# A change to a kernel

A Trainium2 kernel in raw Bass. Each change is traced through the code before it is run; then its result is given, and at the end why.

## The inputs

From the reference program:

~~~python
kernel_name = 'mk_gps_d1_gnn_r8_88e38e'
~~~

The reference program's inputs, by name, type and shape:

~~~text
x: float32 [6250, 256]
src: int32 [200000]
dst: int32 [200000]
L0_gnn_W1: float32 [256, 128]
L0_gnn_b1: float32 [128]
L0_gnn_W2: float32 [128, 1]
L0_gnn_b2: float32 [1]
L0_mix_kln_weight: float32 [8, 1, 32]
L0_mix_kln_bias: float32 [8, 1, 32]
L0_mix_vln_weight: float32 [8, 1, 32]
L0_mix_vln_bias: float32 [8, 1, 32]
L0_ffn_router_w1: float32 [256, 128]
L0_ffn_router_b1: float32 [128]
L0_ffn_router_w2: float32 [128, 6]
L0_ffn_router_b2: float32 [6]
L0_ffn_expert_w1: float32 [6, 256, 256]
L0_ffn_expert_b1: float32 [6, 256]
L0_ffn_expert_w2: float32 [6, 256, 256]
L0_ffn_expert_b2: float32 [6, 256]
L0_ffn_expert_w3: float32 [6, 256, 256]
L0_ffn_expert_b3: float32 [6, 256]
~~~

## The kernel

This version passes the check below. Parts that the changes do not touch are left out, as marked.

~~~python
from contextlib import ExitStack
import numpy as np
import concourse.bass as bass
from concourse import mybir
ALU = mybir.AluOpType
ACT = mybir.ActivationFunctionType
AX = mybir.AxisListType
F32 = mybir.dt.float32
I32 = mybir.dt.int32
U32 = mybir.dt.uint32
P = 128
NODES, DIM = 6250, 256
EDGES = 200000
HID = 128
HEADS = 8
HEAD_DIM = DIM // HEADS
EXPERTS = 6
HALVES = DIM // P
LN_EPS = 1e-5
HEAD_EPS = 1e-5
BLOCKS = -(-NODES // P)
LAST_ROWS = NODES - (BLOCKS - 1) * P
ROW = DIM + 1
LEVELS = 18
# ... lines 25 to 30 stand in the diff
DST_MASK = 2**DST_BITS - 1
BLOCK_SHIFT = DST_BITS + 7
KEY_BASE = 0x38000000
PAD_KEY = float(np.array([KEY_BASE | (BLOCKS * P) << DST_BITS], np.int32).view(np.float32)[0])
CHUNKS = -(-EDGES // P)
GROUP = 11
GROUPS_PER_BLOCK = 3
STEPS_PER_BLOCK = GROUP * GROUPS_PER_BLOCK
STEPS = STEPS_PER_BLOCK * BLOCKS
assert STEPS >= CHUNKS + BLOCKS - 1
# ... lines 41 to 57 left out
    return level not in (TURNED, LEVELS - 1, LEVELS)
# ... lines 59 to 73 left out
def gps_layer(nc, a, out, y_table):
    with ExitStack() as ctx:
        def sb(name, shape, dt=F32):
            return ctx.enter_context(nc.sbuf_tensor(name, shape, dt))
        def sem(name):
            return ctx.enter_context(nc.semaphore(name))
        base = sb("base", [P, BLOCKS, DIM])
# ... lines 81 to 98 left out
        gathered = gath_mem[:, 0:GROUP * ROW].rearrange("p (s n) -> p s n", s=GROUP)
        onehot = sort_mem[:, :].rearrange("p (s n) -> p s n", s=STEPS_PER_BLOCK)
        used = [0]
        def early(n):
            at = used[0]
            used[0] += n
            assert used[0] <= (BLOCKS + 1) * ROW
            return acc_mem[:, at:at + n]
        def slots(t, n=2):
            return t.rearrange("p (s n) -> p s n", s=n)
        xnT = feat_mem[:, :].rearrange("p (h n) -> p h n", h=HALVES)
# ... lines 110 to 121 stand in the diff
        late = [0]
        def after(n):
            at = late[0]
            late[0] += n
            assert late[0] <= HALVES * BLOCKS * P
            return feat_mem[:, at:at + n]
        w1, w2, w3 = (after(EXPERTS * HALVES * DIM).rearrange("p (e h n) -> p e h n", e=EXPERTS, h=HALVES) for _ in range(3))
        x2, xn2, y_acc = after(DIM), after(DIM), after(DIM)
        next_T, this_T = (after(DIM).rearrange("p (h n) -> p h n", h=HALVES) for _ in range(2))
# ... lines 131 to 133 left out
        ident, lane, centre, ones, same_head = (sb(n, [P, P]) for n in ("ident", "lane", "centre", "ones", "same_head"))
        kv = sb("kv", [P, HALVES, P])
        gnn_w1, router_w1 = sb("gnn_w1", [P, HALVES, HID]), sb("router_w1", [P, HALVES, HID])
        gnn_w2, gnn_b1, gnn_b2, router_b1 = (sb(n, [P, 1]) for n in ("gnn_w2", "gnn_b1", "gnn_b2", "router_b1"))
# ... lines 138 to 142 left out
        bound = sb("bound", [P, BLOCKS + 1], I32)
        below = sb("below", [P, 2, BLOCKS + 1])
        cut = acc_mem[:, used[0]:used[0] + (BLOCKS + 1) * (COLS // P)].rearrange("p (b c) -> p b c", b=BLOCKS + 1)
        used[0] += (BLOCKS + 1) * (COLS // P)
        assert used[0] <= (BLOCKS + 1) * ROW
        counts = sb("counts", [BLOCKS, 8])
        chunk_w, neg_block, acc_w = (sb(n, [BLOCKS, P]) for n in ("chunk_w", "neg_block", "acc_w"))
        upto = sb("upto", [BLOCKS, BLOCKS])
        edge_no = sb("edge_no", [P, STEP_TILES])
        last_block, step_limit, late_block = (sb(n, [BLOCKS, 1]) for n in ("last_block", "step_limit", "late_block"))
        late_flag = sb("late_flag", [1, 1], I32)
# ... lines 154 to 160 stand in the diff
        top_f, top_w = sb("top_f", [P, 2]), sb("top_w", [P, 4])
        gate_1, gate_2, gates = (sb(n, [P, EXPERTS]) for n in ("gate_1", "gate_2", "gates"))
        turned = ctx.enter_context(nc.psum_tensor("turned", [P, COLS], F32))
        front = ctx.enter_context(nc.psum_tensor("front", [P, COLS], F32))
        def bank(i):
# ... lines 166 to 176 stand in the diff
        ps_late = turned[0:1, STEPS:STEPS + 1]
        ps_h1, ps_h2 = (bank(n)[:, 0:DIM].rearrange("p (h n) -> p h n", h=HALVES) for n in range(2))
        ps_y = bank(3)[:, 0:DIM]
        ps_x2T = bank(2)[:, 0:DIM].rearrange("p (h n) -> p h n", h=HALVES)
        ps_b3 = bank(2)[:, 0:DIM]
        ps_router = bank(2)[:, DIM:DIM + P]
        ps_l = bank(2)[:, DIM:DIM + EXPERTS]
# ... lines 184 to 192 stand in the diff
            late_ready ffn_step ffn_pass x2_var x2_std x2_norm x2T_ps x2T_ready router_ps router_ready logits_ps logit_max_ready
            exp_ready top_diff_ready top_exp_ready gates_ready gatesT_ps gatesT_ready b3_ps this_ready y_begun
            h1_ps h1_ready h2_ps h2_ready ey_ps ey_added row_stored""".split()
        S = {name: sem(name) for name in names}
# ... lines 197 to 213 stand in the diff
            return t[:, half * HALF:(half + 1) * HALF]
        block = ctx.enter_context(nc.Block())
        @block.sync
        def _(sp):
            sp.dma_start(src_in[0:LOAD_ROWS, :], a["src"].rearrange("(p c) -> p c", p=LOAD_ROWS)).then_inc(S["edges_loaded"], 16)
            sp.dma_start(dst_in[0:LOAD_ROWS, :], a["dst"].rearrange("(p c) -> p c", p=LOAD_ROWS)).then_inc(S["edges_loaded"], 16)
            sp.dma_start(base[:, 0:FULL, :], a["x"][0:FULL * P, :].rearrange("(b p) d -> p b d", p=P)).then_inc(S["x_loaded"], 16)
            sp.wait_ge(S["x_zeroed"], 1)
            sp.dma_start(base[0:LAST_ROWS, FULL, :], a["x"][FULL * P:NODES, :]).then_inc(S["x_loaded"], 16)
            sp.dma_start(gnn_w1[:, :, :], a["L0_gnn_W1"].rearrange("(h p) n -> p h n", p=P)).then_inc(S["small_loaded"], 16)
            sp.dma_start(gnn_b1[:, :], a["L0_gnn_b1"].rearrange("(p o) -> p o", o=1)).then_inc(S["small_loaded"], 16)
# ... lines 225 to 228 left out
            sp.dma_start(router_w2[:, :], a["L0_ffn_router_w2"]).then_inc(S["small_loaded"], 16)
            sp.dma_start(router_b2[:, :], a["L0_ffn_router_b2"].rearrange("(o e) -> o e", o=1)).then_inc(S["small_loaded"], 16)
            sp.dma_start(b3[:, :], a["L0_ffn_expert_b3"]).then_inc(S["small_loaded"], 16)
            with nc.allow_non_contiguous_dma(reason="biases and head weights with the feature on the partition, once"):
                for bias, name in ((b1, "L0_ffn_expert_b1"), (b2, "L0_ffn_expert_b2")):
                    for h in range(HALVES):
                        sp.dma_start(bias[:, :, h], a[name][:, h * P:(h + 1) * P].rearrange("e p -> p e")).then_inc(S["small_loaded"], 16)
                for t, name in ((k_col_w, "kln_weight"), (k_col_b, "kln_bias")):
                    for h in range(HALVES):
                        rows = a["L0_mix_" + name].rearrange("g o c -> (g o c)")[h * P:(h + 1) * P]
                        sp.dma_start(t[:, h:h + 1], rows.rearrange("(p o) -> p o", o=1)).then_inc(S["ln_loaded"], 16)
# ... lines 240 to 252 stand in the diff
            def store_all(first):
                with sp.Fori(0, FULL) as b:
                    sp.wait_ge(S["ey_added"], 1 + EXPERTS * (first + b + 1))
                    sp.dma_start(out[bass.ds(b * P, P), :], y_acc).then_inc(S["row_stored"], 16)
                sp.wait_ge(S["ey_added"], 1 + EXPERTS * (first + BLOCKS))
                sp.dma_start(out[FULL * P:NODES, :], y_acc[0:LAST_ROWS, :]).then_inc(S["row_stored"], 16)
                sp.wait_ge(S["row_stored"], 1 + 16 * (first + BLOCKS))
            store_all(0)
            with sp.If(sp.value_load(late_flag[:, :], min_val=0, max_val=1)):
                store_all(BLOCKS)
        @block.gpsimd
        def _(pool):
# ... lines 265 to 267 left out
            nc.gpsimd.memset(ident[:, :], 0.0).then_inc(S["pool_step"], 1)
# ... lines 269 to 271 left out
            nc.gpsimd.iota(step_limit[:, :], pattern=[[0, 1]], base=STEPS_PER_BLOCK + NORM_AT + 1, channel_multiplier=STEPS_PER_BLOCK,
                           allow_small_or_imprecise_dtypes=True).then_inc(S["pool_step"], 1)
            nc.gpsimd.memset(dst_ahead[:, STEPS:TABLE].bitcast(F32), 0.0).then_inc(S["consts"], 1)
            nc.gpsimd.memset(rel_ahead[:, STEPS:TABLE], 0.0).then_inc(S["consts"], 1)
            nc.gpsimd.memset(ln_eps[:, :], LN_EPS).then_inc(S["consts"], 1)
            nc.gpsimd.memset(ones[:, :], 1.0).then_inc(S["consts"], 1)
            nc.gpsimd.memset(neg_block[:, :], -float(P)).then_inc(S["consts"], 1)
# ... lines 279 to 287 stand in the diff
            nc.gpsimd.iota(edge_no[:, :], pattern=[[P, STEP_TILES]], base=0, channel_multiplier=1,
# ... lines 289 to 295 stand in the diff
                                    pattern=[[1, BLOCKS]], channel_multiplier=-1).then_inc(S["consts"], 1)
            nc.gpsimd.affine_select(out=last_block[:, :], in_=last_block[:, :], compare_op=ALU.not_equal, fill=1.0,
                                    base=-(BLOCKS - 1), pattern=[[0, 1]], channel_multiplier=1).then_inc(S["pool_step"], 1)
# ... lines 299 to 309 stand in the diff
            nc.gpsimd.tensor_tensor(centre[:, :], centre[:, :], ident[:, :], ALU.add).then_inc(S["consts"], 1)
            pool.nop().then_inc(S["zed_ready"], 1)
            pool.wait_ge(S["x_stats_ready"], BLOCKS)
            nc.gpsimd.tensor_scalar(x_bias, x_mean_var[:, :, 1], LN_EPS, None, ALU.add).then_inc(S["pool_step"], 1)
            pool.wait_ge(S["pool_step"], n + 2)
            nc.gpsimd.tensor_tensor(x_rstd, x_bias, minus_half[:, :], ALU.pow).then_inc(S["pool_step"], 1)
            pool.wait_ge(S["pool_step"], n + 3)
            nc.gpsimd.tensor_tensor(x_bias, x_mean_var[:, :, 0], x_rstd, ALU.mult).then_inc(S["pool_step"], 1)
            pool.wait_ge(S["pool_step"], n + 4)
            nc.gpsimd.tensor_scalar(x_bias, x_bias, -1.0, None, ALU.mult).then_inc(S["x_norm"], 1)
# ... lines 320 to 346 stand in the diff
            spread(PAIRS, 1, n)
            n += SPREAD_LINKS * (PAIRS + 1)
            pool.wait_ge(S["gate_ready"], 1)
            nc.gpsimd.tensor_tensor(y_scale, x_rstd, gate, ALU.mult).then_inc(S["y_params"], 1)
            nc.gpsimd.tensor_tensor(y_bias, x_bias, gate, ALU.mult).then_inc(S["y_params"], 1)
            pool.wait_ge(S["ln_loaded"], 16 * N_MIX_LOADS)
            pool.wait_ge(S["z_copied"], 2)
            for h in range(HALVES):
                last = nc.gpsimd.tensor_scalar(diag_sum[:, h, :], ident[:, :], z_sum[:, h:h + 1], None, ALU.mult)
                last.then_inc(S["diag_ready"], 1)
            nc.gpsimd.tensor_tensor(kw_sum, k_col_w, z_sum, ALU.mult).then_inc(S["pool_step"], 1)
            nc.gpsimd.tensor_tensor(kv_a, kv_a, v_row_w, ALU.mult).then_inc(S["pool_step"], 1)
            nc.gpsimd.tensor_scalar(kv_b, v_row_b, float(NODES), None, ALU.mult).then_inc(S["pool_step"], 1)
            pool.wait_ge(S["z_row_ready"], 1)
            nc.gpsimd.tensor_tensor(z_row, z_row, v_row_w, ALU.mult).then_inc(S["pool_step"], 1)
            pool.wait_ge(S["pool_step"], n + 4)
            nc.gpsimd.tensor_tensor(kv_b, kv_b, z_row, ALU.add).then_inc(S["pool_step"], 1)
            pool.wait_ge(S["pool_step"], n + 5)
            for h in range(HALVES):
                nc.gpsimd.tensor_scalar(kv_a[:, h, :], kv_a[:, h, :], k_col_w[:, h:h + 1], None, ALU.mult).then_inc(S["pool_step"], 1)
                nc.gpsimd.tensor_scalar(kv_b[:, h, :], kv_b[:, h, :], k_col_b[:, h:h + 1], None, ALU.mult).then_inc(S["pool_step"], 1)
                nc.gpsimd.tensor_scalar(z_row[:, h, :], v_row_b[:, h, :], kw_sum[:, h:h + 1], None, ALU.mult).then_inc(S["pool_step"], 1)
            pool.wait_ge(S["pool_step"], n + 5 + 3 * HALVES)
            nc.gpsimd.tensor_tensor(kv_a, kv_a, kv_b, ALU.add).then_inc(S["pool_step"], 1)
            pool.wait_ge(S["pool_step"], n + 6 + 3 * HALVES)
            nc.gpsimd.tensor_tensor(kv_a, kv_a, z_row, ALU.add).then_inc(S["pool_step"], 1)
            pool.wait_ge(S["pool_step"], n + 7 + 3 * HALVES)
            nc.gpsimd.tensor_tensor(kv_a, kv_a, same_head[:, :].unsqueeze(1).broadcast_to([P, HALVES, P]),
                                    ALU.mult).then_inc(S["pool_step"], 1)
            pool.wait_ge(S["pool_step"], n + 8 + 3 * HALVES)
            nc.gpsimd.tensor_scalar(kv_a, kv_a, 1.0 / NODES, None, ALU.mult).then_inc(S["pool_step"], 1)
# ... lines 378 to 386 stand in the diff
                for g in range(GROUPS_PER_BLOCK):
                    pool.wait_ge(S["idx_staged"], GROUPS_PER_BLOCK * i + g + 1)
                    for start, end in RUNS:
                        pool.wait_ge(S["sum_ps"], STEPS_PER_BLOCK * i + g * GROUP + end + STEPS_PER_BLOCK - GROUP)
                        pool.nop().then_inc(S["slot_free"], 1)
                        for slot in range(start, end):
                            j = g * GROUP + slot
                            nc.gpsimd.indirect_dma_start(
                                out=gathered[:, slot, :], out_offset=None, in_=y_table,
# ... lines 396 to 402 stand in the diff
            act.nop().then_inc(S["h2_ready"], HALVES)
            act.wait_ge(S["small_loaded"], 16 * N_SMALL)
            act.wait_ge(S["x_loaded"], 32)
            act.wait_ge(S["x_norm"], 1)
            def norm(u, tiles):
                act.wait_ge(S["xT_ps"], u)
                for s in range(tiles):
                    act.wait_ge(S["x_norm"], 1)
                    nc.scalar.activation(xs[:, s, :], base[:, 2 * u + s, :], ACT.Identity, bias=x_bias[:, bass.ds(2 * u + s, 1)],
                                         scale=x_rstd[:, bass.ds(2 * u + s, 1)]).then_inc(S["xs_ready"], 1)
            def keep_turned(u, tiles):
                act.wait_ge(S["xT_ps"], u + 1)
# ... lines 415 to 466 stand in the diff
                for half in range(2):
                    act.wait_ge(half_turned[half], turns_before(level, bit))
                    if d == HALF:
                        if half == 1:
                            nc.scalar.activation(half_view(into, 1), half_view(turned, 1), ACT.Copy).then_inc(upper_copied[1], 1)
                        else:
                            act.nop().then_inc(upper_copied[0], 1)
# ... lines 474 to 492 stand in the diff
            act.wait_ge(S["steps_ps"], 2)
            act.wait_ge(S["chunk_ready"], 1)
            nc.scalar.activation(step_acc, front[0:1, 0:STEPS], ACT.Copy).then_inc(S["acc_row_ready"], 1)
            act.wait_ge(S["picked_ps"], 1)
            nc.scalar.activation(step_rel, front[:, 0:STEPS], ACT.Copy).then_inc(S["tables_ready"], 1)
            def stage(i, g):
                at = slice(g * GROUP, (g + 1) * GROUP)
                act.wait_ge(S["sum_ps"], STEPS_PER_BLOCK * i + GROUP * (g + 1))
                act.wait_ge(S["tables_ready"], 3)
                nc.scalar.activation(step_idx[:, at], dst_ahead[:, bass.ds(STEPS_PER_BLOCK * i + GROUP * g, GROUP)],
# ... lines 503 to 546 left out
            with nc.scalar.Fori(2, BLOCKS) as i:
# ... lines 548 to 550 left out
            with nc.scalar.If(act.value_load(late_flag[:, :], min_val=0, max_val=1)):
                act_round(None, BLOCKS - 1, False, False, True)
                with nc.scalar.Fori(0, FULL) as b:
                    act_round(None, b + BLOCKS, False, True, True)
# ... lines 555 to 563 stand in the diff
            pe.wait_ge(S["z_zeroed"], 1)
            def turn_rows(u, tiles):
                pe.wait_ge(S["xs_ready"], 2 * u + tiles)
                pe.wait_ge(S["xT_ready"], u)
                for s in range(tiles):
# ... lines 569 to 592 stand in the diff
                    for h in range(HALVES):
                        part = zed[:, s, h * P:(h + 1) * P]
# ... lines 595 to 620 stand in the diff
                    pe.wait_ge(sorted_half[half], instructions_before(level, bit))
# ... lines 622 to 642 stand in the diff
            last.then_inc(S["counts_ps"], 1)
# ... lines 644 to 650 stand in the diff
                    last = nc.tensor.matmul(ps[:, at:to], w[:, :], past_block[:, at:to], start=True, stop=True)
                last.then_inc(S["steps_ps"], 1)
            pe.wait_ge(S["edges_ready"], 2)
# ... lines 654 to 656 left out
            for tile in range(STEP_TILES):
                at, to = tile * P, min(tile * P + P, STEPS)
# ... lines 659 to 678 left out
            def first_layer(n, e):
# ... lines 680 to 683 left out
                for o in range(HALVES):
                    for h in range(HALVES):
                        last = nc.tensor.matmul(ps_h1[:, o, :], w1[:, e, h, o * P:(o + 1) * P], this_T[:, h, :],
                                                start=(h == 0), stop=(h == 1))
                last.then_inc(S["h1_ps"], 1)
            def second_layer(m, e):
                pe.wait_ge(S["h2_ready"], HALVES * m + HALVES)
                pe.wait_ge(S["h1_ready"], HALVES * m + 2 * HALVES)
                for o in range(HALVES):
                    for h in range(HALVES):
                        last = nc.tensor.matmul(ps_h2[:, o, :], w2[:, e, h, o * P:(o + 1) * P], h1_T[:, e % 2, h, :],
                                                start=(h == 0), stop=(h == 1))
                last.then_inc(S["h2_ps"], 1)
            def third_layer(m, e):
                pe.wait_ge(S["ey_added"], m + 1)
                pe.wait_ge(S["h2_ready"], HALVES * m + 2 * HALVES)
                for h in range(HALVES):
                    last = nc.tensor.matmul(ps_y, h2_T[:, e % 2, h, :], w3[:, e, h, :], start=(h == 0), stop=(h == 1))
                last.then_inc(S["ey_ps"], 1)
            def pe_round(i, n, steps, experts, lead):
                for j in range(STEPS_PER_BLOCK):
# ... lines 705 to 718 left out
                    if lead and j == TURN_AT:
                        pe.wait_ge(S["x2_norm"], n + 2)
                        pe.wait_ge(S["y_begun"], n + 1)
                        for h in range(HALVES):
                            last = nc.tensor.transpose(ps_x2T[:, h, :], xn2[:, h * P:(h + 1) * P], ident[:, :])
                        last.then_inc(S["x2T_ps"], 1)
                    if lead and j == ROUTER_AT:
                        pe.wait_ge(S["x2T_ready"], n + 2)
                        for h in range(HALVES):
                            last = nc.tensor.matmul(ps_router, router_w1[:, h, :], next_T[:, h, :], start=(h == 0), stop=(h == 1))
# ... lines 729 to 747 left out
        def _(dve):
# ... lines 749 to 778 left out
            def exchange(level, bit, half):
# ... lines 780 to 804 left out
                for t, op in ((0, ALU.min), (1, ALU.max)):
                    if bit == level - 1:
                        last = nc.vector.scalar_tensor_tensor(o[:, :, t, :], sides[1 - r], -1.0, sides[r], ALU.mult, op)
                    else:
                        last = nc.vector.tensor_tensor(o[:, :, t, :], sides[0], sides[1], op)
# ... lines 810 to 850 left out
            for tile in range(STEP_TILES):
                at, to = tile * P, min(tile * P + P, STEPS)
# ... lines 853 to 870 left out
            def add_sums(i, j):
                at = STEPS_PER_BLOCK * i + j
                place = dve.snap(place_regs[j % GROUP], min_val=0, max_val=BLOCKS * ROW)
                sums = acc_mem[:, bass.ds(place, ROW)]
# ... lines 875 to 877 left out
            def normalise(n, b, steps, piece):
                links = FFN_LINKS * n + piece
# ... lines 880 to 905 left out
            def route(n, j):
                links = FFN_LINKS * n + N_NORM
# ... lines 908 to 984 left out
def kernel(**inputs):
# ... lines 986 to 994 left out
    y_table = nc.dram_tensor("gated_rows", (BLOCKS * P, ROW), F32, kind="Internal").ap()
# ... lines 996 to 998 left out
~~~

## The check

Each version is built for the chip and then run in the instruction-level simulator with its race detector on. The run must end, and the outputs must be finite and agree with the reference within bounds. A version can fail by a data race, a semaphore race, a deadlock, NaN or inf, wrong values, a read of memory that it has not written, or a refusal by the build. The simulator fills memory that was never written with NaN and refuses most reads of bytes that still belong to an earlier tile.

## Change 1, to the kernel above

~~~diff
--- before.py
+++ after.py
@@ -25,6 +25,13 @@
 COLS = 2**LEVELS // P
 HALF = COLS // 2
 TURNED = 7
+FRONT_FIRST = (1, 11)
+FRONT_AT = {8: (11, 14), 9: (14, 17), 10: (17, 20), 11: (20, 22)}
+FRONT_END = 12
+MIX_LEVELS = (15, 16, 17)
+MIX_TILES = 4
+MIX_BATCHES = -(-BLOCKS // MIX_TILES)
+Y_TILES = 4
 LOAD_ROWS = 125
 LOAD_COLS = EDGES // LOAD_ROWS
 DST_BITS = 13
@@ -110,12 +117,11 @@
         x_stats = early(6 * BLOCKS).rearrange("p (b n) -> p b n", n=6)
         x_mean_var = early(2 * BLOCKS).rearrange("p (b n) -> p b n", n=2)
         x_rstd, x_bias, gate, y_scale, y_bias = (early(BLOCKS) for _ in range(5))
-        xs, dev, dev2, zed = (slots(early(2 * DIM)) for _ in range(4))
-        xsT = early(2 * DIM).rearrange("p (h n) -> p h n", h=HALVES)
-        mixT = early(DIM).rearrange("p (h n) -> p h n", h=HALVES)
+        xs, dev, zed = (slots(early(2 * DIM)) for _ in range(3))
+        xsT, sqT = (early(2 * DIM).rearrange("p (h n) -> p h n", h=HALVES) for _ in range(2))
         hid = early(2 * P)
-        y_out = slots(early(2 * ROW))
-        dev_sum, dev_r, dev_std = (early(2 * HEADS) for _ in range(3))
+        y_out = early(2 * Y_TILES * ROW).rearrange("p (s t n) -> p s t n", s=2, t=Y_TILES)
+        std, std_eps, over_std = (early(2 * HEADS) for _ in range(3))
         k_col_w, k_col_b, z_sum, kw_sum = (early(HALVES) for _ in range(4))
         v_row_w, v_row_b, z_row, kv_a, kv_b = (early(DIM).rearrange("p (h n) -> p h n", h=HALVES) for _ in range(5))
         diag_sum = early(DIM).rearrange("p (h n) -> p h n", h=HALVES)
@@ -154,7 +160,8 @@
         ln_eps = sb("ln_eps", [P, 1])
         step_idx = sb("step_idx", [P, STEPS_PER_BLOCK], U32)
         minus_half = sb("minus_half", [P, BLOCKS])
-        half_power, minus_one, over_count, head_eps = (sb(n, [P, 2 * HEADS]) for n in ("half_power", "minus_one", "over_count", "head_eps"))
+        minus_one, head_eps = (sb(n, [P, 2 * HEADS]) for n in ("minus_one", "head_eps"))
+        head_mean = sb("head_mean", [P, P // HEAD_DIM])
         den, stats, mean_var = sb("den", [P, 2]), sb("stats", [P, 6]), sb("mean_var", [P, 2])
         rstd, logit_max, exp_l = sb("rstd", [P, 2]), sb("logit_max", [P, 1]), sb("exp_l", [P, EXPERTS])
         exp_sum, probs, top, top_i = sb("exp_sum", [P, 2]), sb("probs", [P, 8]), sb("top", [P, 8]), sb("top_i", [P, 8], U32)
@@ -166,11 +173,13 @@
             return front[:, i * BANK:(i + 1) * BANK]
         ps_xT = bank(0).rearrange("p (h n) -> p h n", h=HALVES)
         ps_dev = slots(bank(1))
+        ps_devT = bank(1).rearrange("p (h n) -> p h n", h=HALVES)
         ps_hid = bank(2)[:, 0:2 * P]
+        ps_var = bank(2)[:, 2 * P + BLOCKS:2 * P + BLOCKS + 2 * HEADS]
         ps_z = bank(3)[:, 0:HALVES * (P + 1)].rearrange("p (h n) -> p h n", h=HALVES)
         ps_logit = bank(2)[:, 2 * P:2 * P + BLOCKS]
         ps_z_row = bank(0)[:, 0:DIM].rearrange("p (h n) -> p h n", h=HALVES)
-        ps_mix = bank(1)[:, 0:DIM]
+        ps_mix = [front[:, s * MIX_TILES * DIM:(s + 1) * MIX_TILES * DIM].rearrange("p (t n) -> p t n", t=MIX_TILES) for s in range(2)]
         ps_counts = bank(3)[0:BLOCKS, 0:4]
         ps_end = bank(3)[0:BLOCKS, 4:5]
         ps_sum = [turned[:, BANK * i:BANK * i + ROW] for i in range(SUM_BANKS)]
@@ -184,9 +193,9 @@
         ps_gates_T = bank(2)[0:EXPERTS, DIM + P:DIM + 2 * P]
         names = """x_loaded x_zeroed edges_loaded small_loaded ln_loaded consts weights_loaded
             key_step pool_step act_step x_stat x_stats_ready x_norm
-            xs_ready xT_ps xT_ready xT_filed hid_ps hid_ready logit_ps dev_ps dev_ready zed_ready z_summed z_zeroed
-            z_copied diag_ready z_row_ps z_row_ready kv_final gate_ready y_params y_ready
-            mix_staged mix_ps mix_done
+            xs_ready xT_ps xT_ready xT_filed devT_ps square_ready hid_ps hid_ready dev_ps dev_ready var_ps std_ready zed_ready
+            z_summed z_zeroed z_copied diag_ready z_row_ps z_row_ready kv_final gate_ready y_params y_ready
+            mix_ps mix_done
             fields_ready edges_ready below_ready counts_ps counts_ready ends_ps past_ready steps_ps chunk_ready
             acc_row_ready pick_ready pick_used picked_ps tables_ready acc_zeroed
             idx_staged slot_free onehot_ready sum_ps sum_added
@@ -197,17 +206,16 @@
         sorted_half = [sem("sorted_half0"), sem("sorted_half1")]
         half_turned = [sem("half_turned0"), sem("half_turned1")]
         upper_copied = [sem("upper_copied0"), sem("upper_copied1")]
-        y_stored = [sem("y_stored0"), sem("y_stored1")]
+        y_stored = [sem(f"y_stored{s}") for s in range(2)]
         rows_in = [sem(f"rows_in{i}") for i in range(GROUP)]
-        N_CONSTS = 20
-        SPREAD_LINKS = 1 + HEAD_DIM.bit_length() - 1 + 4
+        N_CONSTS = 18
+        SPREAD_LINKS = 2
         N_SMALL = 13
         N_MIX_LOADS = 6
         FULL = BLOCKS - 1
         PAIRS = FULL // 2
-        MIX_LEVEL = 11
-        TILES_PER_LEVEL = BLOCKS // (LEVELS - MIX_LEVEL)
-        assert TILES_PER_LEVEL * (LEVELS - MIX_LEVEL) == BLOCKS
+        Y_PAIRS = FULL // (2 * Y_TILES)
+        assert 2 * Y_TILES * Y_PAIRS == FULL
         N_NORM, N_ROUTE = 5, 10
         FFN_LINKS = N_NORM + N_ROUTE
         def half_view(t, half):
@@ -240,13 +248,15 @@
             for t, name in ((v_row_w, "vln_weight"), (v_row_b, "vln_bias")):
                 sp.dma_start(t.rearrange("p h n -> p (h n)"),
                              a["L0_mix_" + name].rearrange("g o c -> (g o c)").partition_broadcast(P)).then_inc(S["ln_loaded"], 16)
-            with sp.Fori(0, PAIRS) as i:
+            rows = Y_TILES * P
+            with sp.Fori(0, Y_PAIRS) as i:
                 for s in range(2):
                     sp.wait_ge(S["y_ready"], 2 * i + s + 1)
-                    sp.dma_start(y_table[bass.ds((2 * i + s) * P, P), :], y_out[:, s, :]).then_inc(y_stored[s], 16)
-            sp.wait_ge(S["y_ready"], BLOCKS)
-            sp.dma_start(y_table[FULL * P:BLOCKS * P, :], y_out[:, 0, :]).then_inc(y_stored[0], 16)
-            sp.wait_ge(S["mix_done"], 1 + BLOCKS)
+                    sp.dma_start(y_table[bass.ds((2 * i + s) * rows, rows), :].rearrange("(t p) n -> p t n", p=P),
+                                 y_out[:, s, :, :]).then_inc(y_stored[s], 16)
+            sp.wait_ge(S["y_ready"], 2 * Y_PAIRS + 1)
+            sp.dma_start(y_table[FULL * P:BLOCKS * P, :], y_out[:, 0, 0, :]).then_inc(y_stored[0], 16)
+            sp.wait_ge(S["mix_done"], MIX_BATCHES)
             for w, name in ((w1, "L0_ffn_expert_w1"), (w2, "L0_ffn_expert_w2"), (w3, "L0_ffn_expert_w3")):
                 for e in range(EXPERTS):
                     sp.dma_start(w[:, e, :, :], a[name][e].rearrange("(h p) n -> p h n", p=P)).then_inc(S["weights_loaded"], 16)
@@ -279,9 +289,8 @@
             nc.gpsimd.memset(acc_w[:, :], float(ROW)).then_inc(S["consts"], 1)
             nc.gpsimd.memset(probs[:, :], -1.0).then_inc(S["consts"], 1)
             nc.gpsimd.memset(minus_half[:, :], -0.5).then_inc(S["consts"], 1)
-            nc.gpsimd.memset(half_power[:, :], 0.5).then_inc(S["consts"], 1)
             nc.gpsimd.memset(minus_one[:, :], -1.0).then_inc(S["consts"], 1)
-            nc.gpsimd.memset(over_count[:, :], 1.0 / (HEAD_DIM - 1)).then_inc(S["consts"], 1)
+            nc.gpsimd.memset(head_mean[:, :], 0.0).then_inc(S["pool_step"], 1)
             nc.gpsimd.memset(head_eps[:, :], HEAD_EPS).then_inc(S["consts"], 1)
             nc.gpsimd.iota(lane[:, :], pattern=[[1, P]], base=0, channel_multiplier=0,
                            allow_small_or_imprecise_dtypes=True).then_inc(S["consts"], 1)
@@ -289,7 +298,7 @@
                            allow_small_or_imprecise_dtypes=True).then_inc(S["consts"], 1)
             nc.gpsimd.iota(step_no, pattern=[[1, STEPS]], base=0, channel_multiplier=0,
                            allow_small_or_imprecise_dtypes=True).then_inc(S["consts"], 1)
-            pool.wait_ge(S["pool_step"], 5)
+            pool.wait_ge(S["pool_step"], 6)
             nc.gpsimd.affine_select(out=ident[:, :], in_=ident[:, :], compare_op=ALU.not_equal, fill=1.0, base=0,
                                     pattern=[[-1, P]], channel_multiplier=1).then_inc(S["consts"], 1)
             nc.gpsimd.affine_select(out=upto[:, :], in_=upto[:, :], compare_op=ALU.is_ge, fill=0.0, base=0,
@@ -299,11 +308,12 @@
             nc.gpsimd.affine_select(out=step_limit[:, :], in_=step_limit[:, :], compare_op=ALU.not_equal, fill=float(2 * STEPS),
                                     base=-(BLOCKS - 1), pattern=[[0, 1]], channel_multiplier=1).then_inc(S["pool_step"], 1)
             pool.wait_ge(S["consts"], N_CONSTS - 1)
-            pool.wait_ge(S["pool_step"], 7)
+            pool.wait_ge(S["pool_step"], 8)
             for h in range(P // HEAD_DIM):
                 part = slice(h * HEAD_DIM, (h + 1) * HEAD_DIM)
                 nc.gpsimd.memset(same_head[part, part], 1.0).then_inc(S["pool_step"], 1)
-            n = 7 + P // HEAD_DIM
+                nc.gpsimd.memset(head_mean[part, h:h + 1], 1.0 / (HEAD_DIM - 1)).then_inc(S["pool_step"], 1)
+            n = 8 + 2 * (P // HEAD_DIM)
             pool.wait_ge(S["pool_step"], n)
             nc.gpsimd.tensor_scalar(centre[:, :], same_head[:, :], -1.0 / HEAD_DIM, None, ALU.mult).then_inc(S["pool_step"], 1)
             pool.wait_ge(S["pool_step"], n + 1)
@@ -320,27 +330,15 @@
             n += 4
             def spread(u, tiles, first):
                 links = first + SPREAD_LINKS * u
-                by_head = [v[:, 0:tiles, :].rearrange("p s (h c) -> p (s h) c", c=HEAD_DIM) for v in (dev, dev2, zed)]
                 heads = tiles * HEADS
-                pool.wait_ge(S["dev_ready"], u + 1)
-                nc.gpsimd.tensor_tensor(by_head[1], by_head[0], by_head[0], ALU.mult).then_inc(S["pool_step"], 1)
-                links += 1
-                pool.wait_ge(S["pool_step"], links)
-                width = HEAD_DIM // 2
-                while width:
-                    pair = (by_head[1][:, :, 0:width], by_head[1][:, :, width:2 * width])
-                    to = pair[0] if width > 1 else dev_sum[:, 0:heads].unsqueeze(2)
-                    nc.gpsimd.tensor_tensor(to, pair[0], pair[1], ALU.add).then_inc(S["pool_step"], 1)
-                    links, width = links + 1, width // 2
-                    pool.wait_ge(S["pool_step"], links)
-                steps = ((dev_r, dev_sum, over_count, ALU.mult), (dev_sum, dev_r, half_power, ALU.pow),
-                         (dev_r, dev_sum, head_eps, ALU.add), (dev_std, dev_r, minus_one, ALU.pow))
-                for to, of, by, op in steps:
-                    nc.gpsimd.tensor_tensor(to[:, 0:heads], of[:, 0:heads], by[:, 0:heads], op).then_inc(S["pool_step"], 1)
-                    links += 1
-                    pool.wait_ge(S["pool_step"], links)
+                by_head = [v[:, 0:tiles, :].rearrange("p s (h c) -> p (s h) c", c=HEAD_DIM) for v in (dev, zed)]
+                pool.wait_ge(S["std_ready"], u + 1)
+                nc.gpsimd.tensor_tensor(std_eps[:, 0:heads], std[:, 0:heads], head_eps[:, 0:heads], ALU.add).then_inc(S["pool_step"], 1)
+                pool.wait_ge(S["pool_step"], links + 1)
+                nc.gpsimd.tensor_tensor(over_std[:, 0:heads], std_eps[:, 0:heads], minus_one[:, 0:heads], ALU.pow).then_inc(S["pool_step"], 1)
+                pool.wait_ge(S["pool_step"], links + 2)
                 pool.wait_ge(S["z_summed"], u + 1)
-                nc.gpsimd.tensor_tensor(by_head[2], by_head[0], dev_std[:, 0:heads].unsqueeze(2).broadcast_to([P, heads, HEAD_DIM]),
+                nc.gpsimd.tensor_tensor(by_head[1], by_head[0], over_std[:, 0:heads].unsqueeze(2).broadcast_to([P, heads, HEAD_DIM]),
                                         ALU.mult).then_inc(S["zed_ready"], 1)
             with nc.gpsimd.Fori(0, PAIRS) as u:
                 spread(u, 2, n)
@@ -378,9 +376,24 @@
             pool.wait_ge(S["pool_step"], n + 9 + 3 * HALVES)
             nc.gpsimd.tensor_tensor(kv[:, :, :], kv_a, ident[:, :].unsqueeze(1).broadcast_to([P, HALVES, P]),
                                     ALU.add).then_inc(S["kv_final"], 1)
-            pool.wait_ge(y_stored[0], 1 + 16 * (PAIRS + 1))
-            pool.wait_ge(y_stored[1], 1 + 16 * PAIRS)
-            pool.wait_ge(S["mix_done"], 1 + BLOCKS)
+            def gated(at, s, tiles, sets, rounds, first):
+                links = first + 2 * sets
+                rows = y_out[:, s, 0:tiles, 0:DIM]
+                scale, shift = (v[:, bass.ds(at, tiles)].unsqueeze(2).broadcast_to([P, tiles, DIM]) for v in (y_scale, y_bias))
+                pool.wait_ge(y_stored[s], 1 + 16 * rounds)
+                nc.gpsimd.tensor_tensor(rows, base[:, bass.ds(at, tiles), :], scale, ALU.mult).then_inc(S["pool_step"], 1)
+                nc.gpsimd.tensor_copy(y_out[:, s, 0:tiles, DIM:ROW], gate[:, bass.ds(at, tiles)].unsqueeze(2)).then_inc(S["pool_step"], 1)
+                pool.wait_ge(S["pool_step"], links + 2)
+                nc.gpsimd.tensor_tensor(rows, rows, shift, ALU.add).then_inc(S["y_ready"], 1)
+            pool.wait_ge(S["y_params"], 2)
+            n += 9 + 3 * HALVES
+            with nc.gpsimd.Fori(0, Y_PAIRS) as i:
+                for s in range(2):
+                    gated((2 * i + s) * Y_TILES, s, Y_TILES, 2 * i + s, i, n)
+            gated(FULL, 0, 1, 2 * Y_PAIRS, Y_PAIRS, n)
+            for s in range(2):
+                pool.wait_ge(y_stored[s], 1 + 16 * (Y_PAIRS + (s == 0)))
+            pool.wait_ge(S["mix_done"], MIX_BATCHES)
             pool.wait_ge(S["below_ready"], 4)
             nc.gpsimd.memset(acc_mem[:, :], 0.0).then_inc(S["acc_zeroed"], 1)
             with nc.gpsimd.Fori(0, BLOCKS) as i:
@@ -396,7 +409,6 @@
                                 in_offset=bass.IndirectOffsetOnAxis(ap=step_idx[:, j:j + 1], axis=0)).then_inc(rows_in[slot], 16)
         @block.scalar
         def _(act):
-            act.nop().then_inc(S["mix_done"], 1)
             for s in range(2):
                 act.nop().then_inc(y_stored[s], 1)
             act.nop().then_inc(S["h1_ready"], HALVES)
@@ -415,52 +427,50 @@
                 act.wait_ge(S["dev_ps"], u)
                 act.wait_ge(S["xT_filed"], u)
                 nc.scalar.activation(xsT[:, :, 0:tiles * P], ps_xT[:, :, 0:tiles * P], ACT.Copy).then_inc(S["xT_ready"], 1)
-            def hidden(u, tiles):
-                act.wait_ge(S["hid_ps"], u + 1)
-                act.wait_ge(S["logit_ps"], u + 1)
-                nc.scalar.activation(hid[:, 0:tiles * P], ps_hid[:, 0:tiles * P], ACT.Relu, bias=gnn_b1[:, 0:1]).then_inc(S["hid_ready"], 1)
-                act.wait_ge(S["dev_ps"], u + 1)
-                act.wait_ge(S["zed_ready"], u + 1)
-                nc.scalar.activation(dev[:, 0:tiles, :], ps_dev[:, 0:tiles, :], ACT.Copy).then_inc(S["dev_ready"], 1)
             def file_turned(u, tiles):
                 act.wait_ge(S["xT_ready"], u + 1)
                 act.wait_ge(S["x_norm"], 1)
                 nc.scalar.activation(xnT[:, :, bass.ds(2 * P * u, tiles * P)], xsT[:, :, 0:tiles * P], ACT.Copy).then_inc(S["xT_filed"], 1)
+            def front_round(u):
+                tiles, next_tiles, far_tiles = (2 if not isinstance(u, int) or u + k < PAIRS else 1 for k in range(3))
+                act.wait_ge(S["devT_ps"], u + 1)
+                act.wait_ge(S["var_ps"], u)
+                nc.scalar.activation(sqT[:, :, 0:tiles * P], ps_devT[:, :, 0:tiles * P], ACT.Square).then_inc(S["square_ready"], 1)
+                act.wait_ge(S["hid_ps"], u + 1)
+                nc.scalar.activation(hid[:, 0:tiles * P], ps_hid[:, 0:tiles * P], ACT.Relu, bias=gnn_b1[:, 0:1]).then_inc(S["hid_ready"], 1)
+                following = not isinstance(u, int) or u + 1 <= PAIRS
+                if following:
+                    keep_turned(u + 1, next_tiles)
+                act.wait_ge(S["dev_ps"], u + 1)
+                act.wait_ge(S["zed_ready"], u + 1)
+                nc.scalar.activation(dev[:, 0:tiles, :], ps_dev[:, 0:tiles, :], ACT.Copy).then_inc(S["dev_ready"], 1)
+                act.wait_ge(S["var_ps"], u + 1)
+                nc.scalar.activation(std[:, 0:tiles * HEADS], ps_var[:, 0:tiles * HEADS], ACT.Sqrt).then_inc(S["std_ready"], 1)
+                if not isinstance(u, int) or u + 2 <= PAIRS:
+                    norm(u + 2, far_tiles)
+                if following:
+                    file_turned(u + 1, next_tiles)
             norm(0, 2)
             keep_turned(0, 2)
             norm(1, 2)
             file_turned(0, 2)
-            with nc.scalar.Fori(0, PAIRS - 2) as u:
-                hidden(u, 2)
-                keep_turned(u + 1, 2)
-                norm(u + 2, 2)
-                file_turned(u + 1, 2)
-            for u in range(PAIRS - 2, PAIRS):
-                tiles = 2 if u + 1 < PAIRS else 1
-                hidden(u, 2)
-                keep_turned(u + 1, tiles)
-                if u + 2 <= PAIRS:
-                    norm(u + 2, 1)
-                file_turned(u + 1, tiles)
-            hidden(PAIRS, 1)
-            act.wait_ge(S["z_summed"], 1 + PAIRS + 1)
-            nc.scalar.activation(kv_a, ps_z[:, :, 0:P], ACT.Copy).then_inc(S["z_copied"], 1)
-            nc.scalar.activation(z_sum, ps_z[:, :, P], ACT.Copy).then_inc(S["z_copied"], 1)
-            act.wait_ge(S["logit_ps"], 1 + PAIRS + 1)
-            nc.scalar.activation(gate, ps_logit, ACT.Sigmoid, bias=gnn_b2[:, 0:1]).then_inc(S["gate_ready"], 1)
-            act.wait_ge(S["z_row_ps"], HALVES)
-            nc.scalar.activation(z_row, ps_z_row, ACT.Copy).then_inc(S["z_row_ready"], 1)
-            def gated(t, s, pair):
-                act.wait_ge(y_stored[s], 1 + 16 * pair)
-                act.wait_ge(S["y_params"], 2)
-                nc.scalar.activation(y_out[:, s, 0:DIM], base[:, t, :], ACT.Identity, bias=y_bias[:, bass.ds(t, 1)],
-                                     scale=y_scale[:, bass.ds(t, 1)])
-                nc.scalar.activation(y_out[:, s, DIM:ROW], gate[:, bass.ds(t, 1)], ACT.Copy).then_inc(S["y_ready"], 1)
-            act.wait_ge(S["gate_ready"], 1)
-            with nc.scalar.Fori(0, PAIRS) as i:
-                for s in range(2):
-                    gated(2 * i + s, s, i)
-            gated(FULL, 0, PAIRS)
+            front_round(0)
+            with nc.scalar.Fori(*FRONT_FIRST) as u:
+                front_round(u)
+            def finish_front():
+                for u in range(PAIRS - 2, PAIRS + 1):
+                    front_round(u)
+                act.wait_ge(S["z_summed"], 1 + PAIRS + 1)
+                nc.scalar.activation(kv_a, ps_z[:, :, 0:P], ACT.Copy).then_inc(S["z_copied"], 1)
+                nc.scalar.activation(z_sum, ps_z[:, :, P], ACT.Copy).then_inc(S["z_copied"], 1)
+                nc.scalar.activation(gate, ps_logit, ACT.Sigmoid, bias=gnn_b2[:, 0:1]).then_inc(S["gate_ready"], 1)
+                act.wait_ge(S["z_row_ps"], HALVES)
+                nc.scalar.activation(z_row, ps_z_row, ACT.Copy).then_inc(S["z_row_ready"], 1)
+            def keep_mixed(batch):
+                at, to = batch * MIX_TILES, min(batch * MIX_TILES + MIX_TILES, BLOCKS)
+                act.wait_ge(S["mix_ps"], batch + 1)
+                act.wait_ge(S["y_ready"], -(-to // Y_TILES))
+                nc.scalar.activation(base[:, at:to, :], ps_mix[batch % 2][:, 0:to - at, :], ACT.Copy).then_inc(S["mix_done"], 1)
             def copy_upper(level, bit):
                 into = keys[exchanges_before(level, bit) % 2]
                 d = distance(bit)
@@ -474,19 +484,20 @@
                         continue
                     pairs_in, pairs_out = (half_view(t, half).rearrange("p (g t d) -> p g t d", t=2, d=d) for t in (turned, into))
                     nc.scalar.activation(pairs_out[:, :, 1, :], pairs_in[:, :, 1, :], ACT.Copy).then_inc(upper_copied[half], 1)
+            mixed = 0
             for level in range(TURNED + 1, LEVELS + 1):
-                copy_upper(level, level - 1)
-                copy_upper(level, TURNED - 1)
-                first = (level - MIX_LEVEL) * TILES_PER_LEVEL
-                if 0 <= first < BLOCKS:
-                    act.wait_ge(S["kv_final"], 1)
-                    with nc.scalar.Fori(first, first + TILES_PER_LEVEL) as t:
-                        act.wait_ge(S["mix_ps"], t + 1)
-                        act.wait_ge(S["kv_final"], 1)
-                        nc.scalar.activation(mixT, xnT[:, :, bass.ds(t * P, P)], ACT.Copy).then_inc(S["mix_staged"], 1)
-                        act.wait_ge(S["mix_ps"], 1 + t + 1)
-                        act.wait_ge(S["kv_final"], 1)
-                        nc.scalar.activation(base[:, t, :], ps_mix, ACT.Copy).then_inc(S["mix_done"], 1)
+                for bit in (level - 1, TURNED - 1):
+                    copy_upper(level, bit)
+                    if level in MIX_LEVELS:
+                        keep_mixed(mixed)
+                        keep_mixed(mixed + 1)
+                        mixed += 2
+                if level in FRONT_AT:
+                    with nc.scalar.Fori(*FRONT_AT[level]) as u:
+                        front_round(u)
+                if level == FRONT_END:
+                    finish_front()
+            keep_mixed(mixed)
             for n, t in enumerate((dst_of_edge, src_of_edge)):
                 act.wait_ge(S["fields_ready"], n + 1)
                 nc.scalar.activation(t, t.bitcast(I32), ACT.Copy).then_inc(S["edges_ready"], 1)
@@ -555,9 +566,7 @@
                 act_round(None, 2 * BLOCKS - 1, False, True, False)
         @block.tensor
         def _(pe):
-            pe.nop().then_inc(S["logit_ps"], 1)
             pe.nop().then_inc(S["z_summed"], 1)
-            pe.nop().then_inc(S["mix_ps"], 1)
             pe.nop().then_inc(S["sum_ps"], STEPS_PER_BLOCK)
             pe.wait_ge(S["consts"], N_CONSTS)
             pe.wait_ge(S["small_loaded"], 16 * N_SMALL)
@@ -569,24 +578,6 @@
                     for h in range(HALVES):
                         last = nc.tensor.transpose(ps_xT[:, h, s * P:(s + 1) * P], xs[:, s, h * P:(h + 1) * P], ident[:, :])
                 last.then_inc(S["xT_ps"], 1)
-            def hidden(u, tiles):
-                pe.wait_ge(S["xT_ready"], u + 1)
-                pe.wait_ge(S["hid_ready"], u)
-                for h in range(HALVES):
-                    last = nc.tensor.matmul(ps_hid[:, 0:tiles * P], gnn_w1[:, h, :], xsT[:, h, 0:tiles * P], start=(h == 0), stop=(h == 1))
-                last.then_inc(S["hid_ps"], 1)
-                pe.wait_ge(S["dev_ready"], u)
-                for s in range(tiles):
-                    for h in range(HALVES):
-                        last = nc.tensor.matmul(ps_dev[:, s, h * P:(h + 1) * P], xsT[:, h, s * P:(s + 1) * P], centre[:, :],
-                                                start=True, stop=True)
-                last.then_inc(S["dev_ps"], 1)
-            def logit(u, tiles):
-                pe.wait_ge(S["hid_ready"], u + 1)
-                for s in range(tiles):
-                    last = nc.tensor.matmul(ps_logit[:, bass.ds(2 * u + s, 1)], hid[:, s * P:(s + 1) * P], gnn_w2[:, :], start=True,
-                                            stop=True)
-                last.then_inc(S["logit_ps"], 1)
             def sum_z(u, tiles):
                 pe.wait_ge(S["zed_ready"], 1 + u + 1)
                 for s in range(tiles):
@@ -595,26 +586,60 @@
                         nc.tensor.matmul(ps_z[:, h, 0:P], part, part, start=False, stop=False, skip_group_check=True)
                         last = nc.tensor.matmul(ps_z[:, h, P:P + 1], part, ones[:, 0:1], start=False, stop=False, skip_group_check=True)
                 last.then_inc(S["z_summed"], 1)
+            def front_round(u):
+                tiles, next_tiles = (2 if not isinstance(u, int) or u + k < PAIRS else 1 for k in range(2))
+                width = tiles * P
+                if not isinstance(u, int) or u + 1 <= PAIRS:
+                    turn_rows(u + 1, next_tiles)
+                pe.wait_ge(S["xT_ready"], u + 1)
+                pe.wait_ge(S["dev_ready"], u)
+                for h in range(HALVES):
+                    last = nc.tensor.matmul(ps_devT[:, h, 0:width], centre[:, :], xsT[:, h, 0:width], start=True, stop=True)
+                last.then_inc(S["devT_ps"], 1)
+                pe.wait_ge(S["std_ready"], u)
+                for h in range(HALVES):
+                    last = nc.tensor.matmul(ps_hid[:, 0:width], gnn_w1[:, h, :], xsT[:, h, 0:width], start=(h == 0), stop=(h == 1))
+                last.then_inc(S["hid_ps"], 1)
+                pe.wait_ge(S["square_ready"], u + 1)
+                for s in range(tiles):
+                    for h in range(HALVES):
+                        last = nc.tensor.matmul(ps_dev[:, s, h * P:(h + 1) * P], xsT[:, h, s * P:(s + 1) * P], centre[:, :],
+                                                start=True, stop=True)
+                last.then_inc(S["dev_ps"], 1)
+                if not isinstance(u, int) or u:
+                    sum_z(u - 1, 2)
+                pe.wait_ge(S["hid_ready"], u + 1)
+                heads = P // HEAD_DIM
+                for s in range(tiles):
+                    nc.tensor.matmul(ps_logit[:, bass.ds(2 * u + s, 1)], hid[:, s * P:(s + 1) * P], gnn_w2[:, :], start=True, stop=True)
+                    for h in range(HALVES):
+                        at = s * HEADS + h * heads
+                        last = nc.tensor.matmul(ps_var[:, at:at + heads], sqT[:, h, s * P:(s + 1) * P], head_mean[:, :], start=True,
+                                                stop=True)
+                last.then_inc(S["var_ps"], 1)
             turn_rows(0, 2)
-            turn_rows(1, 2)
-            hidden(0, 2)
-            logit(0, 2)
-            with nc.tensor.Fori(1, PAIRS - 1) as u:
-                turn_rows(u + 1, 2)
-                hidden(u, 2)
-                sum_z(u - 1, 2)
-                logit(u, 2)
-            turn_rows(PAIRS, 1)
-            hidden(PAIRS - 1, 2)
-            sum_z(PAIRS - 2, 2)
-            logit(PAIRS - 1, 2)
-            hidden(PAIRS, 1)
-            sum_z(PAIRS - 1, 2)
-            logit(PAIRS, 1)
-            sum_z(PAIRS, 1)
-            pe.wait_ge(S["diag_ready"], HALVES)
-            for h in range(HALVES):
-                nc.tensor.matmul(ps_z_row[:, h, :], ones[:, :], diag_sum[:, h, :], start=True, stop=True).then_inc(S["z_row_ps"], 1)
+            front_round(0)
+            with nc.tensor.Fori(*FRONT_FIRST) as u:
+                front_round(u)
+            def finish_front():
+                for u in range(PAIRS - 2, PAIRS + 1):
+                    front_round(u)
+                sum_z(PAIRS, 1)
+                pe.wait_ge(S["diag_ready"], HALVES)
+                for h in range(HALVES):
+                    nc.tensor.matmul(ps_z_row[:, h, :], ones[:, :], diag_sum[:, h, :], start=True, stop=True).then_inc(S["z_row_ps"], 1)
+            def mix(batch):
+                if batch == 0:
+                    pe.wait_ge(S["kv_final"], 1)
+                if batch >= 2:
+                    pe.wait_ge(S["mix_done"], batch - 1)
+                for t in range(batch * MIX_TILES, min(batch * MIX_TILES + MIX_TILES, BLOCKS)):
+                    sums = ps_mix[batch % 2][:, t % MIX_TILES, :]
+                    nc.tensor.matmul(sums, ident[:, :], base[:, t, :], start=True, stop=False)
+                    for h in range(HALVES):
+                        last = nc.tensor.matmul(sums[:, h * P:(h + 1) * P], xnT[:, h, t * P:(t + 1) * P], kv[:, h, :],
+                                                start=False, stop=(h == 1))
+                last.then_inc(S["mix_ps"], 1)
             def turn(level, bit):
                 held = keys[exchanges_before(level, bit) % 2]
                 for half in range(2):
@@ -622,21 +647,20 @@
                     for at in range(half * HALF, (half + 1) * HALF, P):
                         last = nc.tensor.transpose(turned[:, at:at + P], held[:, at:at + P], ident[:, :])
                     last.then_inc(half_turned[half], 1)
+            mixed = 0
             for level in range(TURNED + 1, LEVELS + 1):
-                turn(level, level - 1)
-                turn(level, TURNED - 1)
-                first = (level - MIX_LEVEL) * TILES_PER_LEVEL
-                if 0 <= first < BLOCKS:
-                    pe.wait_ge(S["kv_final"], 1)
-                    pe.wait_ge(S["dev_ready"], PAIRS + 1)
-                    with nc.tensor.Fori(first, first + TILES_PER_LEVEL) as t:
-                        pe.wait_ge(S["mix_staged"], t + 1)
-                        pe.wait_ge(S["mix_done"], t + 1)
-                        nc.tensor.matmul(ps_mix, ident[:, :], base[:, t, :], start=True, stop=False)
-                        for h in range(HALVES):
-                            last = nc.tensor.matmul(ps_mix[:, h * P:(h + 1) * P], mixT[:, h, :], kv[:, h, :],
-                                                    start=False, stop=(h == 1))
-                        last.then_inc(S["mix_ps"], 1)
+                for bit in (level - 1, TURNED - 1):
+                    turn(level, bit)
+                    if level in MIX_LEVELS:
+                        mix(mixed)
+                        mix(mixed + 1)
+                        mixed += 2
+                if level in FRONT_AT:
+                    with nc.tensor.Fori(*FRONT_AT[level]) as u:
+                        front_round(u)
+                if level == FRONT_END:
+                    finish_front()
+            mix(mixed)
             pe.wait_ge(S["below_ready"], 4)
             for n, (which, at) in enumerate(((0, 0), (0, 1), (1, 1))):
                 last = nc.tensor.matmul(ps_counts[:, n:n + 1], below[:, which, at:at + BLOCKS], ones[:, 0:1], start=True, stop=True)
@@ -644,7 +668,7 @@
             pe.wait_ge(S["counts_ready"], 2)
             nc.tensor.matmul(ps_end, upto[:, :], counts[:, 4:5], start=True, stop=True).then_inc(S["ends_ps"], 1)
             pe.wait_ge(S["past_ready"], 2)
-            pe.wait_ge(S["mix_done"], 1 + BLOCKS)
+            pe.wait_ge(S["mix_done"], MIX_BATCHES)
             for ps, w in ((turned, chunk_w), (front, acc_w)):
                 for at in range(0, STEPS, BANK):
                     to = min(at + BANK, STEPS)
~~~

### Trace

**Step 1, the hunks in order.**
- Constants: FRONT_FIRST, FRONT_AT, FRONT_END, MIX_LEVELS, MIX_TILES=4, Y_TILES=4.
- `early` buffers: dev2 and mixT go. sqT, std, std_eps and over_std come. y_out becomes [P,2,4,257].
- half_power and over_count go; head_mean [P,4] comes.
- PSUM: ps_devT in bank 1, ps_var in bank 2, ps_mix as two halves of `front`.
- Semaphores: logit_ps and mix_staged go. devT_ps, square_ready, var_ps and std_ready come. N_CONSTS=18, SPREAD_LINKS=2.
- SP stores four tiles per DMA and waits for mix_done 13.
- Pool: shorter `spread`, `gated` moved here, new pool_step bases.
- ACT and PE: `front_round`, spread over levels 8 to 12; `keep_mixed` and `mix` in batches.

**Step 2, trip counts.** BLOCKS=49, FULL=48, PAIRS=24. Front rounds are 0, then 1..10, 11..13, 14..16, 17..19, 20..21, then `range(PAIRS - 2, PAIRS + 1)` = 22..24. Each occurs once, at the same levels on PE and ACT. Y_PAIRS=6 and 2·4·6=48, so the assert holds. Mix has 3 levels × 2 bits × 2 = 12 batches plus `keep_mixed(mixed)`, 13 = MIX_BATCHES. Tile counts: at u=22 they are 2,2,1; at u=23 they are 2,1 with no `norm`; at u=24, 1.

**Step 3, early space.** The printed parts sum to 637 + 1536 + 1024 + 256 + 2056 + 48 + 8 + 1280 + 256 = 7101, and `cut` adds 800. The limit is 50·257 = 12850. Ample.

**Step 4, Pool counters.** Consts lose two memsets: 20 to 18. The head_mean memset makes the first wait 6, the two affine_selects make 8, and eight memsets make n=16. The centre step and x chain reach n+4, then `n += 4`. Spread adds 2·25. The kv chain ends at n+9+6, matched by `n += 9 + 3 * HALVES`. In `gated`, two increments per set match `links = first + 2 * sets`. PE sees head_mean because the last const, centre's add, follows `pool.wait_ge(S["pool_step"], n + 1)`.

**Step 5, can PE and ACT meet in bank 0 or 1?** `turn_rows(u+1)` waits xT_ready ≥ u+1, the previous ps_xT copy. ps_devT overwrites ps_dev after `pe.wait_ge(S["dev_ready"], u)`. ps_dev overwrites ps_devT after square_ready ≥ u+1. At u=0 those are 0 and 1; at u=12, 12 and 13; at u=24, 24 and 25. Every ACT read has finished by then.

**Step 6, bank 2.** ps_hid is 0:256, ps_logit 256:305, ps_var 305:321. PE writes hid after std_ready ≥ u, so the Sqrt read of round u-1 is over. It writes logit and var after hid_ready ≥ u+1, so Relu's read is over. start=True clears bits but not data, as the Trainium skill's PSUM page states, so earlier logit columns survive. The only unfinished accumulation crossing rounds is ps_z, alone in bank 3 during the front.

**Step 7, SBUF reuse in a round.** sqT and hid are rewritten after var_ps ≥ u, following PE's last reads. xsT is rewritten in `keep_turned(u+1)` after dev_ps ≥ u+1, which follows the devT, hid and dev matmuls, and after xT_filed ≥ u+1. dev and std are rewritten after zed_ready ≥ u+1. The initial nop supplies 1, so this means round u-1's multiply has finished. over_std is rewritten after std_ready ≥ u+1, which itself followed that zed_ready. zed waits z_summed ≥ u+1, and `sum_z(u-1)` supplies it before var.

**Step 8, cycle in a round?** For u=1: PE turns tiles 4,5 (norm(2) was issued in ACT round 0), then devT, with dev_ready 1 given. ACT squares with var_ps 1 given. PE hid needs std_ready 1, given in round 0. PE dev leads to ACT's keep_turned(2) and its dev copy. sum_z(0) needs zed_ready 2, which needs std_ready 1 and z_summed 1. PE var follows, then Sqrt. No edge turns back. At u=24, `turn_rows` is absent on PE and `keep_turned` absent on ACT. xs_ready's last demand is 2·24+1=49, the number produced.

**Step 9, values.** centre is symmetric, so `centre.T @ xsT` is the centred feature column. Squares times 1/31 sum over each head's 32 features, landing at column s·8+h·4+k, the order of `(s h)`. Sqrt, plus eps, power -1 matches the removed chain. Padded zero rows give 0 times 1/eps, finite.

**Step 10, y rows.** Set k covers tiles 4k..4k+3. Buffer s in round i waits y_stored ≥ 1+16i: 1 first, 81 at i=5, 97 for the final single tile. The shift add follows pool_step ≥ links+2, so multiply and gate copy have landed. SP waits 2i+s+1 and finally 13. The `(t p) n -> p t n` view agrees with the tile order. The next store on a semaphore needs Pool's wait on the previous full count, so no two share it in flight.

**Step 11, mixing.** xnT is now read by PE directly. Its last write, file_turned(24), sits in ACT round 23; nobody waits xT_filed 25. ACT's z_copied increments come later, ScalarE's queue is strict FIFO per the skill's PSUM page, and kv_final follows z_copied. PE's `pe.wait_ge(S["kv_final"], 1)` therefore covers it. The removed `gated` on ACT relied on the same completion order, its first write having no increment, so the model credits it.

Buffer reuse: mix(2) waits mix_done 1, mix(11) waits 10, mix(12) waits 11. Base is overwritten after y_ready ≥ ceil(to/4): 1, 12, then 13. Each 256-column group closes before its neighbour in the bank starts. A copy spans two banks, as copies from `half_view(turned, 1)` already do.

**Step 12, ps_counts over batch 11?** Batch 11 lives in banks 2 and 3, ps_counts in bank 3, and mix(12) only proves batches up to 10. PE then waits below_ready 4. ACT issues keep_mixed(11) before level 18's `copy_upper`, and the sorted keys behind below need those copies. DVE's wait on upper_copied is in left-out lines; the printed increments point that way. Batch 12 occupies banks 0 and 1 and is closed by `pe.wait_ge(S["mix_done"], MIX_BATCHES)` before acc_w's matmuls reach `front`.

**Step 13, across sort levels.** PE does turn, then front or mix; ACT does copy_upper, then front or keep_mixed. The order is the same, so no crossed wait. Pool's y work needs only finish_front at level 12, before level 15. DVE code is largely left out; a stale mix_done or pool_step wait there cannot be seen.

**Step 14, weighing.** No printed line yields a fault. The riskiest access is ps_counts in bank 3 behind batch 11's copy, closed by below_ready through level 18's upper copies. Next is xnT, closed by kv_final. The forecast is a pass, with residual doubt over the unseen DVE lines.

Verdict before the run: it passes the check (chance of passing: 82 in 100).

### Result

The version passed the check.

## Why change 1 passed

A near version deadlocked:

~~~text
DeadlockException: Deadlock detected!
simulate(): machine quiescent with 5 timeline(s) still parked — deadlock:
  Core 0: PL waits for an instruction of its own.
  The program has branches, so an instruction said to be still to come may never run.
  Core 0: PL is stuck at I-250 (EventSemaphore, just before kernel.py:310): consts (Sem105) is 17 and must be >= 18. PL I-262 (TensorTensor, kernel.py:316) would add 1, but comes 10 instructions after this wait, on the same engine.
[cut]
~~~

From that version to this one (the hunks that bear on the fault; 8 others are left out):

~~~diff
--- before.py
+++ after.py
@@ -207,7 +207,7 @@
         half_turned = [sem("half_turned0"), sem("half_turned1")]
         upper_copied = [sem("upper_copied0"), sem("upper_copied1")]
-        y_stored = [sem(f"y_stored{s}") for s in range(Y_SLOTS)]
+        y_stored = [sem(f"y_stored{s}") for s in range(2)]
         rows_in = [sem(f"rows_in{i}") for i in range(GROUP)]
-        N_CONSTS = 19
+        N_CONSTS = 18
         SPREAD_LINKS = 2
         N_SMALL = 13
~~~

The easy place to break is the hand-kept `consts` count. The change removes the `half_power` and `over_count` memsets, each of which added 1. It adds `head_mean`, whose memsets increment `pool_step`. So 20 increments become 18, and `N_CONSTS = 18` says so.

Pool waits `pool.wait_ge(S["consts"], N_CONSTS - 1)` for 17, which are all the increments issued before it. The eighteenth comes from centre's add, later on the same queue. PE then waits for `N_CONSTS`, which is exactly reached.

The near version held `N_CONSTS = 19`, so the Pool wait asked for 18. The message shows this: `consts` "is 17 and must be >= 18", and I-262, the TensorTensor that would add 1, "comes 10 instructions after this wait, on the same engine". An in-order engine cannot pass a wait to reach the increment that meets it. That rule comes from the message.

The other printed line that differs sets the number of `y_stored` semaphores to 2, and 8 further hunks are left out. Pool parked in its setup code, before its gated-row work, so the near run tells nothing about that work. In the passing version the gated-row counts agree: 13 sets, and `links + 2` for the two `pool_step` increments of each set.

The trace in hindsight. The forecast was right. Step 4 decided it with "Consts lose two memsets: 20 to 18" and the recount of `pool_step`. Step 12 is false in "Batch 12 occupies banks 0 and 1": the batch holds only tile 48, 256 columns, so it lies in bank 0 alone. Steps 12 and 13 rested on left-out DVE lines, and step 11 leaned partly on what the removed `gated` relied on. The pass settles for the simulator the doubts about batch 11 against `ps_counts`, the direct read of `xnT`, and the unseen DVE waits. None of these is settled for the chip.

To carry over. When a change removes or adds initialisers that increment a counted semaphore, recount the increments issued before each wait on it. Check above all a wait whose missing increment would come later on the waiting engine itself.
